# A change to a kernel

A Trainium2 kernel in raw Bass. Each change is traced through the code before it is run; then its result is given, and at the end why.

## The inputs

From the reference program:

~~~python
kernel_name = 'mk_adaln_d1_jaxref_r8_cde214'
_drawn_inputs = setup_inputs
def setup_inputs(seed: int=0):
    np.random.seed(seed)
    _w = jnp.asarray
    def _L0_attn_setup():
        import math
        import jax, jax.numpy as jnp
        import numpy as np
        N_HEADS = 16
        D_EMBED = 128
        key = jax.random.key(seed)
        ks = jax.random.split(key, 5)
        b, l, d = (2, 256, D_EMBED)
        return {'x': jax.random.normal(ks[0], (b, l, d), dtype=jnp.float32), 'w_in': jax.random.normal(ks[1], (3 * d, d), dtype=jnp.float32) * 0.02, 'b_in': jax.random.normal(ks[2], (3 * d,), dtype=jnp.float32) * 0.02, 'w_out': jax.random.normal(ks[3], (d, d), dtype=jnp.float32) * 0.02, 'b_out': jax.random.normal(ks[4], (d,), dtype=jnp.float32) * 0.02}
    _L0_attn_in = _L0_attn_setup()
    def _L0_ffn_setup():
        import jax, jax.numpy as jnp
        import numpy as np
        B, S, D, E, F = (2, 256, 128, 14, 256)
        key = jax.random.key(seed)
        k = jax.random.split(key, 4)
        h = jax.random.normal(k[0], (B, S, D), dtype=jnp.float32)
        router_w = jax.random.normal(k[1], (D, E), dtype=jnp.float32) * 0.02
        w1 = jax.random.uniform(k[2], (E, D, F), dtype=jnp.float32, minval=-1.0, maxval=1.0) * float(np.sqrt(6.0 / D))
        w2 = jax.random.uniform(k[3], (E, F, D), dtype=jnp.float32, minval=-1.0, maxval=1.0) * float(np.sqrt(6.0 / F))
        b1 = jnp.zeros((E, F), dtype=jnp.float32)
        b2 = jnp.zeros((E, D), dtype=jnp.float32)
        return {'h': h, 'router_w': router_w, 'w1': w1, 'b1': b1, 'w2': w2, 'b2': b2}
    _L0_ffn_in = _L0_ffn_setup()
    _L0_c = _w((lambda *s: np.random.randn(*s).astype(np.float32) * 0.05)(32, 128))
    _L0_wmod = _w((lambda *s: np.random.randn(*s).astype(np.float32) * 0.05)(128, 6 * 128) * 128 ** (-0.5))
    _d = {'L0_attn_x': _L0_attn_in['x'], 'L0_attn_w_in': _L0_attn_in['w_in'], 'L0_attn_b_in': _L0_attn_in['b_in'], 'L0_attn_w_out': _L0_attn_in['w_out'], 'L0_attn_b_out': _L0_attn_in['b_out'], 'L0_ffn_router_w': _L0_ffn_in['router_w'], 'L0_ffn_w1': _L0_ffn_in['w1'], 'L0_ffn_b1': _L0_ffn_in['b1'], 'L0_ffn_w2': _L0_ffn_in['w2'], 'L0_ffn_b2': _L0_ffn_in['b2'], 'L0_c': _L0_c, 'L0_wmod': _L0_wmod}
    _x0 = _d['L0_attn_x']
    _d['L0_attn_x'] = jax.random.normal(jax.random.fold_in(jax.random.key(seed), 1), (32, 256, 128), dtype=_x0.dtype)
    del _x0
    return _d
def setup_inputs(seed=0):
    import zlib
    import numpy as np
    out = dict(_drawn_inputs(seed))
    spreads = {'L0_ffn_b1': (0.0, 2.0), 'L0_ffn_b2': (0.0, 2.0)}
    factors = {'L0_attn_w_in': 4.175, 'L0_attn_b_in': 8.0, 'L0_attn_w_out': 4.152, 'L0_attn_b_out': 8.0}
    for name, (base, spread) in spreads.items():
        noise = np.random.default_rng([zlib.crc32(name.encode()), seed]).standard_normal(out[name].shape)
        drawn = base * np.exp(spread * noise) if base else spread * noise
        out[name] = jnp.asarray(drawn.astype(out[name].dtype))
    for name, factor in factors.items():
        out[name] = (out[name] * factor).astype(out[name].dtype)
    return out
~~~

## The kernel

This version passes the check below. Parts that the changes do not touch are left out, as marked.

~~~python
from contextlib import ExitStack
import concourse.bass as bass
from concourse import mybir
from concourse.alu_op_type import AluOpType as ALU
F32 = mybir.dt.float32
BF16 = mybir.dt.bfloat16
I32 = mybir.dt.int32
ACT = mybir.ActivationFunctionType
AX_X = mybir.AxisListType.X
ds = bass.ds
P = 128
D = 128
B = 32
L = 256
LT = L // P
T = B * LT
NTOK = B * L
H = 16
DH = D // H
E = 14
F = 256
FH = F // P
SCALE = float(DH) ** -0.5
# ... lines 24 to 27 left out
assert PAIRS * 4 == LT * H
Q_PART = [0, 1, 2, 0, 1, 0]
K_PART = [0, 0, 0, 1, 1, 2]
COMBOS = len(Q_PART)
# ... lines 32 to 38 stand in the diff
NT = T + E - 1
TURNS = NT // SLOTS
AT_W1, AT_W2, AT_OUT = 2, 4, 5
BUFS = 4
W1X = F + FH
X_CHUNKS = [(0, 1), (1, 2), (2, 4), (4, 8), (8, B)]
MODROWS = 5
MOD_GA, MOD_BIAS, MOD_SCALE, MOD_SHIFT, MOD_GB = range(MODROWS)
def need(eng, sem, value):
    if isinstance(value, int) and value <= 0:
        return
    eng.wait_ge(sem, value)
class Steps:
    def __init__(self, eng, sem, held):
        self.eng, self.sem, self.held, self.base, self.n = eng, sem, held, 0, 0
    def then(self, ins):
        self.after(self.did(ins))
# ... lines 56 to 59 left out
    def after(self, n, plain=False):
# ... lines 61 to 71 left out
class Batch:
    def __init__(self, i, k):
        self.i, self.k = i, k
        self.n = k if isinstance(i, int) and i == 0 else TURN * i + k
    def there(self):
        return not isinstance(self.n, int) or 0 <= self.n < B
    def ago(self, j):
        return Batch(self.i, self.k - j)
    def slot(self, ring):
        return self.k % ring
    def earlier(self, ring):
        assert TURN % ring == 0
        if isinstance(self.i, int) and self.i == 0:
            return self.k // ring
        return (TURN // ring) * self.i + self.k // ring
    def done(self, ahead=0):
        if isinstance(self.n, int):
            return min(self.n + 1 + ahead, B)
# ... lines 90 to 95 stand in the diff
    for k in range(PEELED):
        iteration(Batch(0, k))
    turns = (B - PEELED - 4) // TURN
    assert PEELED + 4 + TURN * turns == B
    if before_loop:
        before_loop()
    with eng.Fori(0, turns) as i:
        if steps:
            steps.enter(i, per_turn)
        for n in range(TURN):
            iteration(Batch(i, PEELED + n))
    if steps:
        steps.leave(turns)
    for k in range(PEELED + TURN * turns, B):
        iteration(Batch(0, k))
    drain()
def in_range(j):
    return not isinstance(j, int) or 0 <= j < NT
def over_tiles(eng, step, lag):
# ... lines 115 to 119 left out
    for j in range(TURNS * SLOTS, NT + lag):
        step(j, j % SLOTS, j // SLOTS)
def build_adaln_attention_moe(nc, x, w_qkv, b_qk, b_v, w_out, b_out, router_w, w1x, w2, b2, c_t, wmod,
                              ident, before, expert_row, first_row, tile_numbers, token_numbers, out):
    with ExitStack() as ctx:
        def sb(name, shape, dt=F32):
            return ctx.enter_context(nc.sbuf_tensor(name, shape, dt))
        def ps(name, shape, dt=F32):
            return ctx.enter_context(nc.psum_tensor(name, shape, dt))
        def sem(name):
            return ctx.enter_context(nc.semaphore(name))
        def dram(name, shape, dt=F32):
            return nc.dram_tensor(name, shape, dt, kind="Internal").ap()
        mod_rows = dram("mod_rows", (B, MODROWS * D))
        parts_dram = dram("parts_dram", (2, 2, 3, P, L), BF16)
        table = dram("table", (PAD_AT + P, ROW))
# ... lines 136 to 138 left out
        ident_s = sb("ident_s", [P, P])
# ... lines 140 to 147 left out
        b_out_s = sb("b_out_s", [B, D])
# ... lines 149 to 152 left out
        expert_s = sb("expert_s", [P, 3, E])
        c_s = sb("c_s", [P, B])
        silu_s = sb("silu_s", [P, 3, B])
        wmod_s = sb("wmod_s", [P, 6 * D])
        mod_s = sb("mod_s", [B, 6 * D])
        rows_out = sb("rows_out", [B, MODROWS, D])
        mod_tmp = sb("mod_tmp", [B, 3, 2 * D])
        shift_a = sb("shift_a", [P, B])
# ... lines 161 to 169 stand in the diff
        k_stack = [sb(f"k_stack{p}", [P, HALF, L], BF16) for p in range(2)]
        bn1 = sb("bn1", [P, LT, 6])
        bn2 = sb("bn2", [P, LT, 6])
        mv = sb("mv", [P, 2, LT, 2])
# ... lines 174 to 177 left out
        h_t = [sb(f"h_t{r}", [P, L]) for r in range(TURN)]
# ... lines 179 to 186 left out
        mod_b = [sb(f"mod_b{r}", [P, MODROWS, D]) for r in range(TURN)]
# ... lines 188 to 191 left out
        rows = [sb(f"rows{r}", [P, LT, ROW]) for r in range(3)]
        top = sb("top", [P, LT])
        below = sb("below", [P, LT, E])
        exp_l = sb("exp_l", [P, LT, E])
# ... lines 196 to 200 left out
        place_i = [sb(f"place_i{r}", [P, LT], I32) for r in range(3)]
        next_row = sb("next_row", [P, E])
        token_id = sb("token_id", [P, LT], I32)
        count_f = sb("count_f", [P, 8, E])
        count_i = sb("count_i", [P, 2, E], I32)
# ... lines 206 to 218 stand in the diff
        hid = sb("hid", [P, BUFS, FH, P])
        y_biased_s = sb("y_biased_s", [P, 2, D])
        y_gated_s = sb("y_gated_s", [P, 2, D])
        out_s = [out_room[:, s, :] for s in range(SLOTS)]
# ... lines 223 to 235 left out
        map_out = [side_a[0:1, n * NT:n * NT + NT] for n in range(2)]
# ... lines 237 to 244 left out
        x_loaded = [sem(f"x_loaded{n}") for n in range(len(X_CHUNKS))]
# ... lines 246 to 253 left out
        mod_b_loaded = [sem(f"mod_b_loaded{r}") for r in range(TURN)]
        pad_set = sem("pad_set")
        pad_stored = sem("pad_stored")
# ... lines 257 to 292 left out
        expl_ready = sem("expl_ready")
        hot_ready = sem("hot_ready")
        ranked = sem("ranked")
        counted = sem("counted")
        placed = sem("placed")
# ... lines 298 to 308 stand in the diff
        w1_ready = sem("w1_ready")
        hid_done = sem("hid_done")
        hid_ready = sem("hid_ready")
        y_done = sem("y_done")
# ... lines 313 to 321 left out
        def load_many(eng, row, at, n, low, high):
            return nc.values_load_multi_w_load_instructions(
                row[0:1, ds(at, n)], (eng.engine,), min_val=low, max_val=high,
                skip_runtime_bounds_check_because="counts and experts are bounded by the shapes")[1]
        def split_by(eng, steps, b):
            eng.wait_ge(qk_ready, b.done())
# ... lines 328 to 330 left out
            steps.then(eng.tensor_copy(parts[:, p, :, 0, :], qk[:, :, :]))
            steps.then(eng.tensor_tensor(rest[:, :, :], qk[:, :, :], parts[:, p, :, 0, :], ALU.subtract))
            steps.plain()
            steps.then(eng.tensor_copy(parts[:, p, :, 1, :], rest[:, :, :]))
            eng.tensor_tensor(parts[:, p, :, 2, :], rest[:, :, :], parts[:, p, :, 1, :], ALU.subtract).then_inc(parts_ready, 1)
        def load_stacks_by(eng, p, sides):
            for side in sides:
                to, part_of = ((q_stack, Q_PART), (k_stack, K_PART))[side]
                for n, part in enumerate(part_of):
                    src = parts_dram[p, side, part].rearrange("(c g) t -> c (g t)", g=HALF)
                    eng.dma_start(to[p][n:P:ROWS, :, :].rearrange("c g t -> c (g t)"), src).then_inc(stacked[p], 16)
        @block.sync
        def _(sp):
            steps = Steps(sp, sp_held, sp_held)
            sp.dma_start(c_s[:, :], c_t).then_inc(c_loaded, 16)
            def load_x(n):
                t = slice(LT * X_CHUNKS[n][0], LT * X_CHUNKS[n][1])
                sp.dma_start(x_s[:, t, :], x_tiles[:, t, :]).then_inc(x_loaded[n], 16)
            load_x(0)
            sp.dma_start(w_qkv_s[:, :, :], w_qkv).then_inc(w_qk_loaded, 16)
            load_x(1)
            sp.dma_start(w_out_s[:, :], w_out).then_inc(w_in_loaded, 16)
            sp.dma_start(b_out_s[:, :], b_out.broadcast_to([B, D])).then_inc(w_in_loaded, 16)
            sp.dma_start(router_s[:, :], router_w).then_inc(w_in_loaded, 16)
            load_x(2)
            def store_parts(b):
                p = b.slot(2)
                sp.wait_ge(parts_ready, b.done())
                sp.dma_start(parts_dram[p].rearrange("q s r t -> r (q s) t"),
# ... lines 360 to 365 stand in the diff
            store_parts(Batch(0, 1))
            load_stacks_by(sp, 1, (0, 1))
            sp.wait_ge(mod_ready, 1)
# ... lines 369 to 374 stand in the diff
                if b.ago(-2).there():
# ... lines 376 to 391 stand in the diff
                need(sp, out_stored[s], 16 * turn)
                sp.dma_start(rows_in[s][:, :], table[ds(rows_of_turn[s], P), :]).then_inc(rows_loaded[s], 16)
            rows_of_turn = []
            over_tiles(sp, load, 0)
            for s in range(SLOTS):
                sp.wait_ge(out_stored[s], 16 * len(range(s, NT, SLOTS)))
        @block.gpsimd
        def _(pool):
            steps = Steps(pool, pool_steps, pool_held)
            pool.memset(ones_s[:, :], 1.0).then_inc(consts_set, 1)
            pool.memset(minus_half[:, :], -0.5).then_inc(consts_set, 1)
# ... lines 403 to 410 stand in the diff
            def mod_row(b, r):
                return mod_b[b.slot(TURN)][:, r:r + 1, :].broadcast_to([P, LT, D])
            def root(count):
                pool.wait_ge(stats, count)
                var = mv[:, :, :, 1:2].rearrange("p k t o -> p (k t o)")
                steps.then(pool.tensor_tensor(rstd[:, 0, :], var, eps_s[:, :], ALU.add))
                pool.tensor_tensor(rstd[:, 1, :], rstd[:, 0, :], minus_half[:, :], ALU.pow).then_inc(rstd_ready, 1)
            def normalise_x(b):
                x_b = x_s[:, ds(LT * b.n, LT), :]
                pool.tensor_tensor(centred1[:, :, :], x_b, mv[:, 0, :, 0:1].broadcast_to([P, LT, D]), ALU.subtract).then_inc(centred, 1)
                pool.wait_ge(rstd_ready, b.n + 1)
                pool.wait_ge(centred, b.done())
                root_of = rstd[:, 1, 0:LT].rearrange("p (t o) -> p t o", o=1).broadcast_to([P, LT, D])
                pool.tensor_tensor(xhat1[b.slot(2)][:, :, :], centred1[:, :, :], root_of, ALU.mult).then_inc(xhat1_ready, 1)
            def attention_rows(b):
                pool.wait_ge(inverted, b.done())
                need(pool, att_turned, b.n)
                def each_head(v):
                    return v.rearrange("p (n o) -> p n o", o=1).broadcast_to([P, LT * H, DH])
                pool.tensor_tensor(att[:, :, :].rearrange("p t (h d) -> p (t h) d", d=DH), each_head(exp_sum[:, b.slot(2), :]),
                                   each_head(inverse[:, :]), ALU.mult).then_inc(att_ready, 1)
            def gate(b):
                pool.wait_ge(mod_b_loaded[b.slot(TURN)], 16 * b.earlier(TURN) + 16)
                need(pool, projected, b.n)
                pool.tensor_tensor(w_gated[:, :], w_out_s[:, :], mod_b[b.slot(TURN)][:, MOD_GA, :], ALU.mult).then_inc(gated, 1)
            def add_bias(b):
                x_b = x_s[:, ds(LT * b.n, LT), :]
                pool.tensor_tensor(x_b, x_b, mod_row(b, MOD_BIAS), ALU.add).then_inc(biased, 1)
            def modulate2(b):
                pool.wait_ge(xhat2_ready, b.done())
                steps.then(pool.tensor_tensor(h_scaled[:, :, :], xhat2[:, :, :], mod_row(b, MOD_SCALE), ALU.mult))
# ... lines 442 to 448 stand in the diff
                                   batch_s[:, :].rearrange("p (t o) -> p t o", o=1), ALU.add)
                steps.then(pool.tensor_tensor(token_id[:, :], token_id[:, :], batch_s[:, :], ALU.add))
# ... lines 451 to 456 stand in the diff
                    pool.indirect_dma_start(table, bass.IndirectOffsetOnAxis(ap=place_i[r][:, t:t + 1], axis=0),
                                            rows[r][:, t, :], None).then_inc(scattered[r], 16)
            for n in range(3):
                root(n + 1)
                normalise_x(Batch(0, n))
            pool.wait_ge(w_in_loaded, 16 * LOADS_IN)
            def load_late(b):
                if b.n == 0:
                    t = slice(LT * X_CHUNKS[4][0], LT * X_CHUNKS[4][1])
                    pool.dma_start(x_s[:, t, :], x_tiles[:, t, :]).then_inc(x_loaded[4], 16)
                if b.n == 1:
                    pool.dma_start(w1x_s[:, :, :], w1x).then_inc(w_moe_loaded, 16)
                if b.n == 2:
# ... lines 470 to 477 stand in the diff
                root(b.n + 4)
                if b.ago(1).there():
                    attention_rows(b.ago(1))
                if b.ago(2).there():
                    modulate2(b.ago(2))
# ... lines 483 to 487 left out
                    add_bias(b.ago(1))
                if b.ago(-3).there():
                    normalise_x(b.ago(-3))
                if b.ago(3).there():
# ... lines 492 to 503 stand in the diff
                scatter(last)
            over_batches(pool, iteration, drain, steps, TURN * STEPS_POOL)
            def store(j, s, turn):
                pool.wait_ge(out_ready, j + 1)
                steps.plain()
                pool.indirect_dma_start(out_rows, bass.IndirectOffsetOnAxis(ap=rows_in[s][:, ID:ROW].bitcast(I32), axis=0),
# ... lines 510 to 512 left out
        def _(act):
# ... lines 514 to 517 left out
            act.dma_start(ident_s[:, :], ident).then_inc(w_qk_loaded, 16)
# ... lines 519 to 529 left out
            def take_att(b):
                act.wait_ge(att_turned, b.done())
                need(act, opt_t_ready, b.n)
                act.copy(att_t[:, :], att_p).then_inc(att_t_ready, 1)
            def router_exp(b):
                act.wait_ge(below_ready, b.done())
                act.activation(exp_l[:, :, :], below[:, :, :], ACT.Exp).then_inc(expl_ready, 1)
            def iteration(b):
# ... lines 538 to 542 left out
                        take_att(b.ago(1))
            def drain():
                last = Batch(0, B - 1)
                router_exp(last.ago(2))
# ... lines 547 to 552 stand in the diff
            act.dma_start(before_f[:, :], before).then_inc(w_in_loaded, 16)
            act.dma_start(expert_s[:, :, :], expert_row.broadcast_to([P, 3 * E])).then_inc(w_in_loaded, 16)
            act.dma_start(tile_no[:, :], tile_numbers).then_inc(w_in_loaded, 16)
            act.dma_start(token_id[:, :], token_numbers).then_inc(w_in_loaded, 16)
            act.dma_start(next_row[:, :], first_row.broadcast_to([P, E])).then_inc(w_in_loaded, 16)
# ... lines 558 to 560 left out
            over_batches(act, iteration, drain)
            def gelu(j, s, turn):
# ... lines 563 to 566 left out
                if in_range(j - AT_W1):
# ... lines 568 to 570 left out
                    for f in range(FH):
                        last = act.activation(hid[:, k % BUFS, f, :], hidden[k % 2][:, f * P:f * P + P], ACT.Gelu,
# ... lines 573 to 576 left out
        def _(pe):
# ... lines 578 to 580 left out
            for n in range(2):
                last = pe.matmul(scores[:, 1, n * 512:n * 512 + B], wmod_s[:, n * D:n * D + D], silu, start=True, stop=True)
            last.then_inc(mod_done, 1)
            for n in range(2):
                last = pe.matmul(scores[0:B, 0, n * 512:n * 512 + 3 * D], silu, wmod_s[:, n * 3 * D:(n + 1) * 3 * D], start=True, stop=True)
            last.then_inc(mod_done, 1)
            def turn_x(b):
                pe.wait_ge(xhat1_ready, b.done())
# ... lines 589 to 593 left out
            def project_q(b):
                pe.wait_ge(h_ready, b.done())
# ... lines 596 to 598 left out
            def project_k(b):
                pe.matmul(side_b[:, L:2 * L], w_qk_s[:, 1, :], h_t[b.slot(TURN)][:, :], start=True, stop=True).then_inc(qk_done, 1)
            def score(b, i):
# ... lines 602 to 606 left out
                for j in range(2):
                    for e in range(2):
                        r = slice(64 * e, 64 * e + 64)
                        at = e * 512 + j * L
# ... lines 611 to 613 left out
            def turn_att(b):
                pe.wait_ge(att_ready, b.done())
                pe.wait_ge(h_ready, b.done(3))
# ... lines 617 to 621 left out
            def project_v(b):
                pe.wait_ge(att_t_ready, b.done())
                pe.matmul(v_p, w_qkv_s[:, 2, :], h_t[b.slot(TURN)][:, :], start=True, stop=True).then_inc(v_done, 1)
            def project_out(b):
                pe.wait_ge(opt_t_ready, b.done())
                pe.wait_ge(gated, b.done())
# ... lines 628 to 630 left out
            def turn_h2(b):
                pe.wait_ge(h2_ready, b.done())
                pe.wait_ge(qk_ready, b.done(4))
                if not b.ago(-4).there():
                    need(pe, counted, b.n)
                for t in range(LT):
                    last = pe.transpose(h2_turn[:, t * P:t * P + P], rows[b.slot(3)][:, t, H2:H2 + D], ident_s[:, :])
                last.then_inc(h2_turned, 1)
            def route(b):
                pe.wait_ge(h2_t_ready, b.done())
                for t in range(LT):
                    last = pe.matmul(logit_p[:, t * E:t * E + E], h2_t[:, t * P:t * P + P], router_s[:, :], start=True, stop=True)
                last.then_inc(logits_done, 1)
            def rank(b):
                pe.wait_ge(hot_ready, b.done())
# ... lines 646 to 657 left out
            def iteration(b):
# ... lines 659 to 677 left out
                if b.ago(2).there():
                    turn_h2(b.ago(2))
                if b.ago(1).there():
                    project_v(b.ago(1))
                score(b, 7)
                if b.ago(2).there():
                    route(b.ago(2))
            def drain():
# ... lines 686 to 696 stand in the diff
                rank(last)
# ... lines 698 to 704 stand in the diff
            experts = []
            def tile(j, s, turn):
                if s == 0:
                    experts[:] = load_many(pe, expert_late, SLOTS * turn, SLOTS, 0, E - 1)
                if in_range(j):
                    pe.wait_ge(rows_loaded[s], 16 * turn + 16)
                    need(pe, x_t_ready, j - 1)
                    pe.transpose(turned[s % 2], rows_in[s][:, H2:H2 + D], ident_s[:, :]).then_inc(x_turned, 1)
# ... lines 713 to 721 left out
                if in_range(j - AT_W2):
# ... lines 723 to 725 left out
                    for f in range(FH):
                        last = pe.matmul(expert_out[k % 2], hid[:, k % BUFS, f, :], w2_s[:, ds(experts[s], 1), f, :],
# ... lines 728 to 731 left out
        def _(dve):
# ... lines 733 to 737 left out
            steps.then(dve.tensor_scalar(silu_s[:, 0, :], silu_s[:, 0, :], 1.0, None, ALU.add))
            steps.then(dve.reciprocal(silu_s[:, 1, :], silu_s[:, 0, :]))
            dve.tensor_tensor(silu_s[:, 2, :], c_s[:, :], silu_s[:, 1, :], ALU.mult).then_inc(silu_done, 1)
# ... lines 741 to 749 left out
            def stats_x(b):
                if isinstance(b.n, int):
                    dve.wait_ge(x_loaded[next(n for n, c in enumerate(X_CHUNKS) if c[0] <= b.n < c[1])], 16)
                sums_of_rows(lambda t: x_row(b, t), bn1, "x")
            def stats_x2(b):
                dve.wait_ge(x2_ready, b.done())
                steps.plain()
                sums_of_rows(lambda t: x2_row(b, t), bn2, "rows")
            def means(of_x, of_rows, taken=0):
                if of_x:
                    need(dve, xhat1_ready, taken)
                    steps.after(step["x"], plain=True)
                    for t in range(LT):
                        last = dve.bn_aggr(mv[:, 0, t, :], bn1[:, t, :])
                if of_rows:
                    steps.after(step["rows"], plain=True)
                    for t in range(LT):
                        last = dve.bn_aggr(mv[:, 1, t, :], bn2[:, t, :])
                last.then_inc(stats, 1)
            def normalise_x2(b, count):
                dve.wait_ge(rstd_ready, count)
                need(dve, h2_ready, b.n)
                for t in range(LT):
                    last = dve.tensor_scalar(xhat2[:, t, :], x2_row(b, t), mv[:, 1, t, 0:1], rstd[:, 1, LT + t:LT + t + 1],
                                             ALU.subtract, ALU.mult)
                last.then_inc(xhat2_ready, 1)
            def make_h(b):
                dve.wait_ge(xhat1_turned, b.done())
                dve.tensor_scalar(h_t[b.slot(TURN)][:, :], xhat_p, scale_a[:, ds(b.n, 1)], shift_a[:, ds(b.n, 1)],
                                  ALU.mult, ALU.add).then_inc(h_ready, 1)
            def take_qk(b):
                dve.wait_ge(qk_done, b.done())
                need(dve, parts_ready, b.n)
                dve.tensor_tensor(qk[:, :, :], side_b[:, :].rearrange("p (s t) -> p s t", s=2),
                                  b_qk_s[:, :].rearrange("p (s o) -> p s o", o=1).broadcast_to([P, 2, L]), ALU.add).then_inc(qk_ready, 1)
            def row_max(b, i):
                dve.wait_ge(scored, PAIRS * b.n + i + 1)
                t, g = i // 4, i % 4 * 2
                to = neg_max[:, b.slot(2), t * H:t * H + H].rearrange("p (e g) -> p e g", e=2)[:, :, g:g + 2]
                dve.tensor_reduce(to, scores[:, (PAIRS * b.k + i) % RING, :].rearrange("p (e j m) -> p e j m", e=2, j=2),
                                  AX_X, ALU.max, negate=True).then_inc(maxed, 1)
            def invert_sums(b):
                dve.wait_ge(exped, PAIRS * b.n + PAIRS)
                need(dve, att_ready, b.n)
                dve.reciprocal(inverse[:, :], exp_sum[:, b.slot(2), :]).then_inc(inverted, 1)
            def weigh_values(b):
                dve.wait_ge(v_done, b.done())
                dve.scalar_tensor_tensor(out=opt_t[:, :], in0=v_p, scalar=b_v_s[:, 0:1], in1=att_t[:, :],
                                         op0=ALU.add, op1=ALU.mult).then_inc(opt_t_ready, 1)
            def take_h2(b):
                dve.wait_ge(h2_turned, b.done())
                need(dve, logits_done, b.n)
                dve.tensor_copy(h2_t[:, :], h2_turn).then_inc(h2_t_ready, 1)
            def residual(b):
                dve.wait_ge(projected, b.done())
                dve.wait_ge(biased, b.done())
                r = b.slot(3)
                need(dve, scattered[r], 16 * LT * b.earlier(3))
                dve.tensor_tensor(rows[r][:, :, X2:X2 + D], x2_p.rearrange("p (t d) -> p t d", t=LT),
                                  x_s[:, ds(LT * b.n, LT), :], ALU.add).then_inc(x2_ready, 1)
# ... lines 810 to 814 left out
            def highest(b):
                dve.wait_ge(logits_done, b.done())
                step["top"] = steps.did(dve.tensor_reduce(top[:, :], logits, AX_X, ALU.max))
            def compare(b):
                steps.after(step["top"])
                dve.tensor_tensor(below[:, :, :], logits, bcast(top[:, :]), ALU.subtract).then_inc(below_ready, 1)
            def candidates(b):
                dve.wait_ge(below_ready, b.done())
# ... lines 823 to 830 left out
            def find_place(b):
                dve.wait_ge(ranked, b.done())
                step["place"] = steps.did(dve.tensor_tensor(place[:, 0], rank_p[:, 0:LT * E].rearrange("p (t e) -> p t e", t=LT),
                                                            per_tile(next_row[:, :]), ALU.add))
            def own_place(b):
                steps.after(step["place"])
                dve.tensor_tensor(next_row[:, :], next_row[:, :], total_p, ALU.add).then_inc(counted, 1)
                step["own"] = steps.did(dve.tensor_tensor(place[:, 1], place[:, 0], one_hot[:, 0:LT, :], ALU.mult))
            def note_place(b):
                steps.after(step["own"])
                dve.tensor_reduce(place_i[b.slot(3)][:, :], place[:, 1], AX_X, ALU.max).then_inc(placed, 1)
            def weigh(b):
                dve.wait_ge(expl_ready, b.done())
                step["weight"] = steps.did(dve.tensor_reduce(weight[:, 0, :], exp_l[:, :, :], AX_X, ALU.add))
            def invert_weight(b):
                steps.after(step["weight"])
                need(dve, weighted, b.n)
                dve.reciprocal(weight[:, 1, :], weight[:, 0, :]).then_inc(weighed, 1)
# ... lines 849 to 853 left out
            dve.tensor_scalar(b_qk_s[:, 0:1], b_qk_s[:, 0:1], SCALE, None, ALU.mult).then_inc(weights_scaled, 1)
            for n in range(2):
                dve.tensor_scalar(w_qk_s[:, n, :].rearrange("p (e d g) -> p e d g", e=2, d=DH),
                                  w_qkv_s[:, n, :].rearrange("p (e g d) -> p e d g", e=2, g=HALF),
                                  (SCALE, 1.0)[n], None, ALU.mult).then_inc(weights_scaled, 1)
            dve.wait_ge(weights_scaled, 3)
            dve.wait_ge(mod_done, 1)
            dve.tensor_copy(shift_a[:, :], scores[:, 1, 0:B])
            steps.then(dve.tensor_scalar(scale_a[:, :], scores[:, 1, 512:512 + B], 1.0, None, ALU.add))
            make_h(Batch(0, 0))
            stats_x(Batch(0, 1))
            means(True, False)
# ... lines 866 to 870 left out
            def take_mod():
                dve.wait_ge(mod_done, 2)
                for n in range(2):
                    dve.tensor_copy(mod_s[:, n * 3 * D:(n + 1) * 3 * D], scores[0:B, 0, n * 512:n * 512 + 3 * D]).then_inc(mod_taken, 1)
            def modulate():
                dve.wait_ge(mod_taken, 2)
                for n, chunk in enumerate((2, 5)):
                    g = mod_s[:, chunk * D:chunk * D + D]
                    w = slice(n * D, n * D + D)
                    steps.then(dve.tensor_scalar(mod_tmp[:, 0, w], g, 0.0, 2.0, ALU.is_ge, ALU.mult))
                    steps.then(dve.tensor_scalar(mod_tmp[:, 1, w], g, -1.0, None, ALU.mult))
                    steps.then(dve.tensor_tensor(mod_tmp[:, 2, w], mod_tmp[:, 1, w], g, ALU.max))
                    steps.then(dve.tensor_scalar(mod_tmp[:, 1, w], mod_tmp[:, 2, w], 0.25, None, ALU.max))
                    steps.then(dve.tensor_scalar(mod_tmp[:, 2, w], mod_tmp[:, 0, w], -1.0, None, ALU.add))
                    steps.then(dve.tensor_tensor(rows_out[:, (0, 4)[n], :], mod_tmp[:, 1, w], mod_tmp[:, 2, w], ALU.mult))
                dve.tensor_tensor(rows_out[:, 1, :], rows_out[:, 0, :], b_out_s[:, :], ALU.mult)
                dve.tensor_scalar(rows_out[:, 2, :], mod_s[:, 4 * D:5 * D], 1.0, None, ALU.add)
# ... lines 888 to 892 left out
            stats_x(Batch(0, 2))
            means(True, False)
            dve.wait_ge(w_in_loaded, 16 * LOADS_IN)
            modulate()
# ... lines 897 to 902 stand in the diff
                if routed.there():
                    highest(routed)
                if fresh.there():
                    stats_x(fresh)
# ... lines 907 to 914 left out
                if norm.there():
                    residual(norm)
                    stats_x2(norm)
                row_max(b, 2)
                if fresh.there() or norm.there():
                    means(fresh.there(), norm.there(), b.n + 3)
# ... lines 921 to 927 left out
                if norm.there():
                    normalise_x2(norm, b.n + 4)
                if tail.there():
                    invert_sums(tail)
                if routed.there():
                    weigh(routed)
                    invert_weight(routed)
# ... lines 935 to 937 left out
                row_max(b, 5)
                row_max(b, 6)
                if norm.there():
                    take_h2(norm)
# ... lines 942 to 947 stand in the diff
                highest(routed)
                compare(routed)
                candidates(routed)
# ... lines 951 to 980 stand in the diff
                highest(last)
                compare(last)
# ... lines 983 to 1023 stand in the diff
            dve.tensor_scalar(tile_row[:, 0:NT], map_out[1], float(PAD_AT), None, ALU.add).then_inc(map_ready, 1)
            dve.wait_ge(map_ready, 1)
            dve.wait_ge(w_moe_loaded, 48)
            now, late = [], []
            def tile(j, s, turn):
                if s == 0:
                    now[:] = load_many(dve, expert_now, SLOTS * turn, SLOTS, 0, E - 1)
                    late[:] = load_many(dve, expert_late, SLOTS * turn, SLOTS, 0, E - 1)
                n, k = j - AT_W2, (s - AT_W2) % SLOTS
                if in_range(n):
                    dve.wait_ge(y_done, n + 1)
                    dve.tensor_tensor(y_biased_s[:, k % 2, :], expert_out[k % 2],
                                      b2_s[:, ds(late[s], 1), :].rearrange("p o d -> p (o d)"), ALU.add).then_inc(y_biased, 1)
                if in_range(j):
                    need(dve, hid_ready, j - BUFS + 1)
                    dve.tensor_copy(w1_e[:, s % BUFS, :], w1x_s[:, ds(now[s], 1), :].rearrange("p o f -> p (o f)")).then_inc(w1_ready, 1)
                if in_range(n):
                    dve.wait_ge(y_biased, n + 1)
                    dve.tensor_tensor(y_gated_s[:, k % 2, :], y_biased_s[:, k % 2, :], rows_in[k][:, GW:GW + D],
                                      ALU.mult).then_inc(y_gated, 1)
                n, k = j - AT_OUT, (s - AT_OUT) % SLOTS
                if in_range(n):
                    dve.wait_ge(y_gated, n + 1)
                    dve.tensor_tensor(out_s[k][:, :], y_gated_s[:, k % 2, :], rows_in[k][:, X2:X2 + D], ALU.add).then_inc(out_ready, 1)
# ... lines 1048 to 1086 left out
    args.append(nc.dram_tensor("out_0_dram", (B, L, D), F32, kind="ExternalOutput").ap())
# ... lines 1088 to 1090 left out
~~~

## The check

Each version is built for the chip and then run in the instruction-level simulator with its race detector on. The run must end, and the outputs must be finite and agree with the reference within bounds. A version can fail by a data race, a semaphore race, a deadlock, NaN or inf, wrong values, a read of memory that it has not written, or a refusal by the build. The simulator fills memory that was never written with NaN and refuses most reads of bytes that still belong to an earlier tile.

## Change 1, to the kernel above

~~~diff
--- before.py
+++ after.py
@@ -32,7 +32,7 @@
 ROWS = 8
 ROOM = NTOK + P
 PAD_AT = E * ROOM
-H2, X2, GW, ID = 0, D, 2 * D, 3 * D
+X2, GW, H2, ID = 0, D, 2 * D, 3 * D
 ROW = 3 * D + 1
 NO_TOKEN = float(1 << 20)
 SLOTS = 16
@@ -90,6 +90,7 @@
         return self.n + 1 + ahead
 PEELED = 4
 TURN = 6
+PADS_AT = {0: range(0, 5), 1: range(5, 10), 2: range(10, E + 1)}
 STEPS_POOL = 6
 STEPS_DVE = 8
 def over_batches(eng, iteration, drain, steps=None, per_turn=0, before_loop=None):
@@ -161,9 +162,9 @@
         scale_a = sb("scale_a", [P, B])
         minus_half = sb("minus_half", [P, 2 * LT])
         eps_s = sb("eps_s", [P, 2 * LT])
-        zero_s = sb("zero_s", [P, 2])
+        gelu_first = sb("gelu_first", [P, 2])
         batch_s = sb("batch_s", [P, LT], I32)
-        pad_tile = sb("pad_tile", [P, ROW])
+        pad_tile = sb("pad_tile", [P, ROW - H2])
         x_s = sb("x_s", [P, T, D])
         out_room = sb("out_room", [P, SLOTS, D])
         q_stack = [sb(f"q_stack{p}", [P, HALF, L], BF16) for p in range(2)]
@@ -206,13 +207,15 @@
         tile_no = sb("tile_no", [NT, 2])
         x_room = x_s[:, :, :].rearrange("p t d -> p (t d)")
         in_expert = sb("in_expert", [NT, 3, E])
-        sums_of = sb("sums_of", [NT, 3, E])
-        map_p = sb("map_p", [NT, 3, E])
-        map_f = sb("map_f", [NT, 5])
+        below_it = sb("below_it", [NT, E, E])
+        tiles_below = sb("tiles_below", [NT, E, E])
+        sums_of = sb("sums_of", [NT, 4, E])
+        first_row_e = sb("first_row_e", [NT, E])
+        map_p = sb("map_p", [NT, 4, E])
+        map_f = sb("map_f", [NT, 8])
         expert_now = sb("expert_now", [1, (TURNS + 2) * SLOTS], I32)
         expert_late = sb("expert_late", [1, (TURNS + 2) * SLOTS], I32)
         tile_row = sb("tile_row", [1, (TURNS + 1) * SLOTS], I32)
-        end_row = sb("end_row", [1, 16], I32)
         rows_in = [x_room[:, s * ROW:s * ROW + ROW] for s in range(SLOTS)]
         x_t = sb("x_t", [P, BUFS, P])
         w1_e = sb("w1_e", [P, BUFS, W1X])
@@ -298,11 +301,9 @@
         weighed = sem("weighed")
         weighted = sem("weighted")
         scattered = [sem(f"scattered{r}") for r in range(3)]
-        ends_ready = sem("ends_ready")
         map_set = sem("map_set")
         map_turned = sem("map_turned")
         map_ready = sem("map_ready")
-        tails_padded = sem("tails_padded")
         rows_loaded = [sem(f"rows_loaded{s}") for s in range(SLOTS)]
         x_turned = sem("x_turned")
         x_t_ready = sem("x_t_ready")
@@ -360,6 +361,7 @@
                              parts[:, p].rearrange("r q s t -> r (q s) t")).then_inc(parts_stored, 16)
                 sp.wait_ge(parts_stored, 16 * b.n + 16)
                 steps.plain()
+            sp.wait_ge(pad_set, 2)
             sp.wait_ge(stacks_set, 4)
             store_parts(Batch(0, 0))
             load_stacks_by(sp, 0, (0,))
@@ -369,6 +371,9 @@
             sp.dma_start(mod_rows, rows_out[:, :, :].rearrange("b r d -> b (r d)")).then_inc(mod_stored, 16)
             load_x(3)
             sp.wait_ge(mod_stored, 16)
+            def pad_front(b):
+                for e in PADS_AT.get(b.n, ()) if isinstance(b.n, int) else ():
+                    sp.dma_start(table[ROOM * e:ROOM * e + P, H2:ROW], pad_tile[:, :]).then_inc(pad_stored, 16)
             def iteration(b):
                 r = b.slot(TURN)
                 sp.dma_start(mod_b[r][:, :, :], mod_rows[ds(b.n, 1), :].broadcast_to([P, MODROWS * D])).then_inc(mod_b_loaded[r], 16)
@@ -376,16 +381,11 @@
                     store_parts(b.ago(-2))
                     sp.wait_ge(scored, PAIRS * b.n + PAIRS)
                     load_stacks_by(sp, b.slot(2), (0, 1))
+                pad_front(b)
             over_batches(sp, iteration, lambda: None)
-            sp.wait_ge(ends_ready, 1)
-            sp.wait_ge(pad_stored, 16)
-            ends = load_many(sp, end_row, 0, E, 0, E * ROOM)
-            for e in range(E):
-                sp.dma_start(table[ds(ends[e], P), :], pad_tile[:, :]).then_inc(tails_padded, 16)
+            sp.wait_ge(map_ready, 1)
             for r in range(3):
                 sp.wait_ge(scattered[r], 16 * LT * len(range(r, B, 3)))
-            sp.wait_ge(tails_padded, 16 * E)
-            sp.wait_ge(map_ready, 1)
             def load(j, s, turn):
                 if s == 0:
                     rows_of_turn[:] = load_many(sp, tile_row, SLOTS * turn, SLOTS, 0, PAD_AT)
@@ -403,8 +403,8 @@
             pool.memset(eps_s[:, :], EPS).then_inc(consts_set, 1)
             pool.memset(one_hot[:, :, :], 0.0).then_inc(consts_set, 1)
             pool.memset(batch_s[:, :], L).then_inc(consts_set, 1)
-            pool.memset(pad_tile[:, 0:ID], 0.0).then_inc(pad_set, 1)
-            pool.memset(pad_tile[:, ID:ROW].bitcast(I32), int(NO_TOKEN)).then_inc(pad_set, 1)
+            pool.memset(pad_tile[:, 0:ID - H2], 0.0).then_inc(pad_set, 1)
+            pool.memset(pad_tile[:, ID - H2:ROW - H2].bitcast(I32), int(NO_TOKEN)).then_inc(pad_set, 1)
             for stack in (q_stack[1], k_stack[1]):
                 pool.memset(stack[:, :, :], 0.0).then_inc(stacks_set, 1)
             pool.wait_ge(consts_set, SETS)
@@ -442,7 +442,6 @@
                 pool.tensor_tensor(rows[b.slot(3)][:, :, H2:H2 + D], h_scaled[:, :, :], mod_row(b, MOD_SHIFT),
                                    ALU.add).then_inc(h2_ready, 1)
             def scatter(b):
-                pool.wait_ge(placed, b.done())
                 pool.wait_ge(weighed, b.done())
                 r = b.slot(3)
                 pool.tensor_tensor(rows[r][:, :, ID:ROW].bitcast(I32), token_id[:, :].rearrange("p (t o) -> p t o", o=1),
@@ -451,6 +450,9 @@
                 pool.tensor_tensor(rows[r][:, :, GW:GW + D], mod_row(b, MOD_GB),
                                    weight[:, 1, :].rearrange("p (t o) -> p t o", o=1).broadcast_to([P, LT, D]),
                                    ALU.mult).then_inc(weighted, 1)
+                if isinstance(b.n, int) and b.n == 0:
+                    pool.wait_ge(pad_stored, 16 * (E + 1))
+                pool.wait_ge(placed, b.done())
                 pool.wait_ge(weighted, b.done())
                 steps.plain()
                 for t in range(LT):
@@ -470,8 +472,6 @@
                     pool.dma_start(w2_s[:, :, :, :], w2).then_inc(w_moe_loaded, 16)
                 if b.n == 3:
                     pool.dma_start(b2_s[:, :, :], b2.broadcast_to([P, E * D])).then_inc(w_moe_loaded, 16)
-                    pool.wait_ge(pad_set, 2)
-                    pool.dma_start(table[PAD_AT:PAD_AT + P, :], pad_tile[:, :]).then_inc(pad_stored, 16)
             def iteration(b):
                 if isinstance(b.n, int):
                     load_late(b)
@@ -492,12 +492,12 @@
                     scatter(b.ago(3))
             def drain():
                 last = Batch(0, B - 1)
+                root(B + 4)
+                modulate2(last.ago(1))
                 attention_rows(last)
                 gate(last)
                 add_bias(last)
-                root(B + 4)
                 scatter(last.ago(2))
-                modulate2(last.ago(1))
                 root(B + 5)
                 modulate2(last)
                 scatter(last.ago(1))
@@ -547,6 +547,8 @@
                 take_att(last)
                 router_exp(last.ago(1))
                 router_exp(last)
+                act.wait_ge(expl_ready, B)
+                act.activation(gelu_first[:, :], exp_l[:, 0, 0:2], ACT.Gelu)
             act.wait_ge(b_qk_turned, 32)
             act.dma_start(b_qk_s[:, :], b_qk_dram).then_inc(w_qk_loaded, 16)
             act.dma_start(b_v_s[:, :], b_v.rearrange("o d -> d o")).then_inc(w_qk_loaded, 16)
@@ -686,11 +688,11 @@
                 last = Batch(0, B - 1)
                 project_out(last.ago(1))
                 rank(last.ago(2))
+                turn_h2(last.ago(1))
                 turn_att(last)
+                route(last.ago(1))
                 project_v(last)
-                turn_h2(last.ago(1))
                 project_out(last)
-                route(last.ago(1))
                 rank(last.ago(1))
                 turn_h2(last)
                 route(last)
@@ -698,7 +700,7 @@
             over_batches(pe, iteration, drain)
             pe.wait_ge(map_set, 1)
             for n in range(2):
-                last = pe.matmul(map_out[n], map_f[:, 3 + n:4 + n], ident_s[0:NT, 0:NT], start=True, stop=True)
+                last = pe.matmul(map_out[n], map_f[:, 6 + n:7 + n], ident_s[0:NT, 0:NT], start=True, stop=True)
             last.then_inc(map_turned, 1)
             pe.wait_ge(map_ready, 1)
             pe.wait_ge(w_moe_loaded, 48)
@@ -897,6 +899,17 @@
             dve.wait_ge(xhat1_ready, 3)
             steps.plain()
             dve.tensor_copy(before_s[:, :], before_f[:, :])
+            dve.tensor_scalar(next_row[:, :], next_row[:, :], float(P), None, ALU.add)
+            def prepare_map():
+                e_row = expert_s[0:NT, 1, :]
+                of_e = e_row.rearrange("p (e o) -> p e o", o=1).broadcast_to([NT, E, E])
+                than_e = e_row.rearrange("p (o e) -> p o e", o=1).broadcast_to([NT, E, E])
+                dve.tensor_tensor(below_it[:, :, :], of_e, than_e, ALU.is_gt)
+                dve.tensor_scalar(first_row_e[:, :], expert_s[0:NT, 2, :], float(P), None, ALU.add)
+                dve.memset(sums_of[:, 0, :], 1.0)
+                steps.then(dve.tensor_copy(sums_of[:, 1, :], e_row))
+                for v in (expert_now, expert_late, tile_row):
+                    steps.then(dve.memset(v[:, :], 0))
             def iteration(b):
                 ahead, fresh = b.ago(-2), b.ago(-3)
                 tail, norm, routed = b.ago(1), b.ago(2), b.ago(3)
@@ -942,6 +955,9 @@
                 if tail.there():
                     weigh_values(tail)
                 row_max(b, 7)
+            def before_loop():
+                dve.wait_ge(x_loaded[4], 16)
+                prepare_map()
             def drain():
                 last = Batch(0, B - 1)
                 routed = last.ago(2)
@@ -951,30 +967,30 @@
                 choose(routed)
                 mark(routed)
                 norm = last.ago(1)
-                invert_sums(last)
                 residual(norm)
                 stats_x2(norm)
                 means(False, True)
                 find_place(routed)
                 own_place(routed)
                 note_place(routed)
+                normalise_x2(norm, B + 4)
+                invert_sums(last)
                 weigh(routed)
                 invert_weight(routed)
-                normalise_x2(norm, B + 4)
+                take_h2(norm)
                 weigh_values(last)
-                take_h2(norm)
-                residual(last)
-                stats_x2(last)
-                means(False, True)
                 highest(norm)
                 compare(norm)
                 candidates(norm)
                 choose(norm)
                 mark(norm)
-                normalise_x2(last, B + 5)
+                residual(last)
+                stats_x2(last)
+                means(False, True)
                 find_place(norm)
                 own_place(norm)
                 note_place(norm)
+                normalise_x2(last, B + 5)
                 weigh(norm)
                 invert_weight(norm)
                 take_h2(last)
@@ -983,41 +999,34 @@
                 candidates(last)
                 choose(last)
                 mark(last)
+                weigh(last)
+                invert_weight(last)
                 find_place(last)
                 own_place(last)
                 note_place(last)
-                weigh(last)
-                invert_weight(last)
-            over_batches(dve, iteration, drain, steps, TURN * STEPS_DVE, lambda: dve.wait_ge(x_loaded[4], 16))
+            over_batches(dve, iteration, drain, steps, TURN * STEPS_DVE, before_loop)
             first_e = expert_s[:, 2, :]
             dve.wait_ge(counted, B)
-            dve.tensor_copy(end_row[:, 0:E], next_row[0:1, :]).then_inc(ends_ready, 1)
-            steps.then(dve.tensor_tensor(count_f[:, 0, :], next_row[:, :], first_e, ALU.subtract))
-            steps.then(dve.tensor_scalar(count_i[:, 0, :], count_f[:, 0, :], float(P - 1), None, ALU.add))
+            steps.then(dve.scalar_tensor_tensor(out=count_i[:, 0, :], in0=next_row[:, :], scalar=float(P - 1 - P), in1=first_e,
+                                                op0=ALU.add, op1=ALU.subtract))
             steps.then(dve.tensor_scalar(count_i[:, 1, :], count_i[:, 0, :], P.bit_length() - 1, None, ALU.arith_shift_right))
-            steps.then(dve.tensor_copy(count_f[:, 2, :], count_i[:, 1, :]))
-            at, shift = 2, 1
-            while shift < E:
-                to = {2: 3, 3: 4, 4: 3}[at]
-                dve.tensor_copy(count_f[:, to, 0:shift], count_f[:, at, 0:shift])
-                steps.then(dve.tensor_tensor(count_f[:, to, shift:E], count_f[:, at, shift:E], count_f[:, at, 0:E - shift], ALU.add))
-                at, shift = to, 2 * shift
-            steps.then(dve.tensor_tensor(count_f[:, 5, :], count_f[:, at, :], count_f[:, 2, :], ALU.subtract))
-            steps.then(dve.tensor_scalar(count_f[:, 6, :], count_f[:, 5, :], -float(P), None, ALU.mult))
-            dve.tensor_tensor(sums_of[:, 2, :], count_f[0:NT, 6, :], first_e[0:NT], ALU.add)
-            dve.memset(sums_of[:, 0, :], 1.0)
-            dve.tensor_copy(sums_of[:, 1, :], expert_s[0:NT, 1, :])
-            tile = tile_no[:, 1:2].broadcast_to([NT, E])
-            dve.tensor_tensor(in_expert[:, 0, :], tile, count_f[0:NT, 5, :], ALU.is_ge)
-            steps.then(dve.tensor_tensor(in_expert[:, 1, :], tile, count_f[0:NT, at, :], ALU.is_ge))
+            steps.then(dve.tensor_copy(count_f[:, 0, :], count_i[:, 1, :]))
+            dve.tensor_scalar(sums_of[:, 3, :], next_row[0:NT, :], -float(P + PAD_AT), None, ALU.add)
+            tiles = count_f[0:NT, 0, :].rearrange("p (o e) -> p o e", o=1).broadcast_to([NT, E, E])
+            steps.then(dve.tensor_tensor(tiles_below[:, :, :], below_it[:, :, :], tiles, ALU.mult))
+            steps.then(dve.tensor_reduce(count_f[0:NT, 1, :], tiles_below[:, :, :], AX_X, ALU.add))
+            steps.then(dve.tensor_tensor(count_f[0:NT, 2, :], count_f[0:NT, 1, :], count_f[0:NT, 0, :], ALU.add))
+            dve.scalar_tensor_tensor(out=sums_of[:, 2, :], in0=count_f[0:NT, 1, :], scalar=-float(P), in1=first_row_e[:, :],
+                                     op0=ALU.mult, op1=ALU.add)
+            tile = tile_no[:, 1:2].rearrange("p (a o) -> p a o", o=1).broadcast_to([NT, 2, E])
+            steps.then(dve.tensor_tensor(in_expert[:, 0:2, :], tile, count_f[0:NT, 1:3, :], ALU.is_ge))
             steps.then(dve.tensor_tensor(in_expert[:, 2, :], in_expert[:, 0, :], in_expert[:, 1, :], ALU.subtract))
-            steps.then(dve.tensor_tensor(map_p[:, :, :], in_expert[:, 2:3, :].broadcast_to([NT, 3, E]), sums_of[:, :, :], ALU.mult))
-            steps.then(dve.tensor_reduce(map_f[:, 0:3], map_p[:, :, :], AX_X, ALU.add))
-            dve.tensor_copy(map_f[:, 3:4], map_f[:, 1:2])
-            steps.then(dve.tensor_tensor(map_p[:, 0, 0:1], tile_no[:, 0:1], map_f[:, 0:1], ALU.mult))
-            dve.tensor_tensor(map_f[:, 4:5], map_p[:, 0, 0:1], map_f[:, 2:3], ALU.add).then_inc(map_set, 1)
-            for v in (expert_now, expert_late, tile_row):
-                steps.then(dve.memset(v[:, :], 0))
+            steps.then(dve.tensor_tensor(map_p[:, :, :], in_expert[:, 2:3, :].broadcast_to([NT, 4, E]), sums_of[:, :, :], ALU.mult))
+            steps.then(dve.tensor_reduce(map_f[:, 0:4], map_p[:, :, :], AX_X, ALU.add))
+            dve.tensor_copy(map_f[:, 6:7], map_f[:, 1:2])
+            steps.then(dve.scalar_tensor_tensor(out=map_f[:, 4:5], in0=map_f[:, 0:1], scalar=tile_no[:, 0:1], in1=map_f[:, 2:3],
+                                                op0=ALU.mult, op1=ALU.add))
+            dve.tensor_tensor(map_f[:, 7:8], map_f[:, 4:5], map_f[:, 3:4], ALU.min).then_inc(map_set, 1)
             dve.wait_ge(map_turned, 1)
             dve.tensor_copy(expert_now[:, 0:NT], map_out[0])
             dve.tensor_copy(expert_late[:, AT_W2:NT + AT_W2], map_out[0])
~~~

### Trace

1. The hunks.
- Row layout becomes X2=0, GW=128, H2=256, ID=384; ROW=385.
- PADS_AT: pads 0..14 over batches 0, 1, 2.
- zero_s is replaced by gelu_first; pad_tile shrinks to [128,129].
- New below_it, tiles_below, first_row_e; sums_of, map_p get 4 rows, map_f 8 columns; end_row goes.
- Semaphores ends_ready, tails_padded go.
- SP waits pad_set 2; pad_front writes table[ROOM*e : +128, H2:ROW] and increments pad_stored; the tail padding goes; map_ready is waited before scattered.
- Pool memsets re-indexed; scatter waits on placed later, and on pad_stored 240 at batch 0; the old pad DMA goes; drain reordered.
- ACT drain gains a Gelu on exp_l.
- PE drain reordered; map matmuls read map_f columns 6, 7.
- DVE: next_row += 128; prepare_map before the loop; drain reordered; map arithmetic rewritten.

2. Pad counts. 5+5+5=15 DMAs, 16*15=240=16*(E+1). PEELED=4, so batches 0..2 have integer n. e=14 gives ROOM*14=PAD_AT, rows up to PAD_AT+128, the table's size. Can the wait at 240 be met early? 240 is the full total, so it needs every completion. scatter(0) runs in Pool's peeled iteration 3 with integer n. SP iteration 2 needs scored 24 and parts of batch 4, none behind scatter(0), so no cycle arises. pad_tile is written before SP reads it through `sp.wait_ge(pad_set, 2)`.

3. Map arithmetic. Taking first_e = ROOM*e (its values come from outside the printed code), next_row = ROOM*e+128+c. count_i = next_row - 1 - first_e = c+127, as before; the shift gives ceil(c/128). below_it[e,e'] = e>e', so the reduce gives the exclusive prefix, and row 2 the inclusive one. map_f[4] = tile_no[0] + first+128 - 128*prefix, with tile_no[0] used as in the old `tile_no[:, 0:1] * map_f[:, 0:1]`. For a tile in expert e, map_f[3] = next_row - 128 - PAD_AT, and `tile_row = map_out[1] + PAD_AT` undoes that offset; map_f[4] carries the same offset only if tile_no[0] holds 128j - PAD_AT, which the passing code also needs, since it adds PAD_AT to the same sum. Unused tiles give min(0,0)+PAD_AT, the pad block.

4. Which rows does a tile load? With c=200: tile 0 at first+128, tile 1 at min(first+256, first+200) = first+200, rows up to first+327, all scattered; 56 tokens repeat across two tiles. With c=50: one tile at min(first+128, first+50) = first+50, so 78 rows lie in the front pad and 50 are tokens. With c=0: no tile.

5. Which columns of a pad row are written? The new DMA is `table[ROOM * e:ROOM * e + P, H2:ROW]`, columns 256..384. The old ones wrote `table[..., :]` from a full-width zero tile. Columns 0..255 (X2, GW) of pad rows are written by nothing: scatters start at first+128. The load is `sp.dma_start(rows_in[s][:, :], table[ds(rows_of_turn[s], P), :])`, all 385 columns.

6. Is a pad row ever loaded? NT = 64+13 = 77. All 77 tiles are used only if the ceilings sum to 77 with counts summing to 8192, which needs a total shortfall of 77*128-8192 = 1664 over 14 experts, an average of 119 out of at most 127. With fractional parts spread out the sum is near 64+7 = 71, leaving about six tiles at PAD_AT. A skewed router with any expert under 128 tokens also loads pad rows. So some load reads table[PAD_AT:PAD_AT+128, 0:256], never written. The simulator fills such memory with NaN.

7. Following those bytes. H2 is zero, so the transpose and both matmuls stay finite. Then `y_gated = y_biased * rows_in[k][:, GW:GW + D]` is NaN on pad partitions, and `out_s = y_gated + rows_in[k][:, X2:X2 + D]` likewise. The store indexes by ID = 1<<20; its bounds handling is in lines 510 to 512, left out, and the passing version carries the same ID on pad rows, which must not land among 8192 rows. Per-partition operations keep the NaN off real tokens. The output is thus clean, but unwritten memory is read by the DMA and NaN is produced on the way by DVE; the check lists both as failures. The unwritten read comes first in time, and it is a DMA copy that moves the fill; the NaN enters arithmetic at y_gated.

8. Repeated tokens. Tiles 0 and 1 of step 4 both scatter the same out rows from two indirect DMAs. `store` waits only on out_ready; no printed wait on out_stored lies between neighbours. The Trainium skill, "DMA: Bandwidth & Descriptors", states that two DMAs through one queue are not ordered. Values are equal, yet two unordered writes to one DRAM row are a possible race. Partial last tiles are the rule, so this overlap comes at the store of the first expert's last tile, early in tile order, before the pad tiles near j=71. The remainder of `store` is left out. The old code's scatters also share one destination tensor with disjoint rows; here rows truly coincide.

9. The Gelu. `act.wait_ge(expl_ready, B)` orders it after the last exp; DVE only reads exp_l afterwards; gelu_first has no printed reader. zero_s has no printed use; lines left out cannot be checked.

10. next_row += 128 follows `wait_ge(w_in_loaded, 16 * LOADS_IN)`. Its first reader is find_place(0) in iteration 3, behind many steps.after waits on later DVE instructions, which complete after it. In the tail, sums_of rows 3 and 2 are each followed by a steps.then before map_p reads them, and map_f[6] precedes steps.then and map_set.

11. Drains. DVE means(norm) feeds Pool root(B+4), which feeds normalise_x2, modulate2(30), PE turn_h2(30), take_h2(30), route(30), highest(30). invert_sums(31) follows normalise_x2 and feeds attention_rows, which follows modulate2(30): consistent. PE turn_att(31) precedes route(30); weigh_values(31) needs project_v after route(30), which needs take_h2(30), earlier on DVE. invert_weight(30) needs weighted 30 from scatter(29), issued before root(B+5). No cycle. rows slot of 30 was cleared by residual's wait on scattered. route(30) overwrites logit_p after take_h2(30), which is behind DVE's reads for 29.

12. Removed SP waits: ends_ready, pad_stored, tails_padded. Loads remain ordered after pads through scattered, which follows Pool's wait at 240.

13. Weighing. Two faults stand. The half-written pad rows are loaded for any realistic count, and give an unwritten read and NaN in y_gated; an expert under 128 tokens brings this forward to an early tile. The duplicate stores are a race that depends on unprinted lines and on timing of equal values. The pad fault follows from printed lines on every schedule and ranks first. The copy moves the fill, and the DVE multiply consumes it as NaN. Forecast: failure by NaN on the way, with an unwritten-read report and a store race as the alternatives, and a pass if only outputs are examined.

Verdict before the run: it produces NaN or inf (chance of passing: 36 in 100).

### Result

The version failed with a data race.

~~~text
RaceCondition: Single-core race (core 0)
WRITE(out_0_dram) without proper synchronization with prior op WRITE(out_0_dram) that updates out_stored4 to 16, but this WRITE only waited on out_stored4 >= 0. Both are SDMA packets (numbered per (queue, engine) ring, over the whole run, in the order their producers registered them): prior is packet #72 on SWDGE queue 0 (qPoolDynamic) engine 9; current is packet #73 on SWDGE queue 0 (qPoolDynamic) engine 0: different SDMA engines of one queue, and nothing but a waited semaphore orders packets across engines. Remedy: wait the earlier DMA's semaphore before issuing the later one, or keep every  [cut]
Prior Instruction I-1687 :  PL DMACopy out=[dt.float32@out_0_dram_set:[[128, 8192], [1, 128]]] in=[dt.float32@out_room_set+512:[[2048, 128], [1, 128]], dt.int32@x_s_set+1924:[[8192, 128], [1, 1]], R[Pool_val_8191_1685]] queue=qPoolDynamic mode=Copy oob_is_err=False cce_op=AluOpType.bypass single_packet=False ant_dge_precooked=False  update:S[out_stored4]+=16
Current Instruction I-1692 :  PL DMACopy out=[dt.float32@out_0_dram_set:[[128, 8192], [1, 128]]] in=[dt.float32@out_room_set+640:[[2048, 128], [1, 128]], dt.int32@x_s_set+2309:[[8192, 128], [1, 1]], R[Pool_val_8191_1690]] queue=qPoolDynamic mode=Copy oob_is_err=False cce_op=AluOpType.bypass single_packet=False ant_dge_precooked=False  update:S[out_stored5]+=16
~~~

## Trying a fix

Step 8 found this fault: packets #72 and #73, from stores of slots 4 and 5, sit on engines 9 and 0, with `out_stored4` awaited only at 0. Each store must await its predecessor's full count; overlap lies only between neighbours, so removing the `ALU.min` is unnecessary.

~~~diff
--- before.py
+++ after.py
@@ -506,4 +506,5 @@
             def store(j, s, turn):
                 pool.wait_ge(out_ready, j + 1)
+                need(pool, out_stored[s - 1], 16 * turn + (16 if s else 0))
                 steps.plain()
                 pool.indirect_dma_start(out_rows, bass.IndirectOffsetOnAxis(ap=rows_in[s][:, ID:ROW].bitcast(I32), axis=0),
~~~

Slot s > 0 awaits 16 * turn + 16 of slot s - 1; slot 0 awaits 16 * turn of slot 15. Pool itself issues each next increment later, so the counts are exact, no wait closes a cycle, and successive stores form a chain. The main risk is the fault from steps 5 to 7: pad rows lack columns 0 to 255, and NaN may be reported once the race is gone. If only stored rows matter, the run passes. Chance of passing: 68 in 100.

The patched version produced NaN or inf.

~~~text
NonfiniteError: table has 32768 nan elements, 66.49350649350649%
~~~

### A second try, on top of the first

The first try's fault is gone, and the one it hid, found in steps 5 to 7, now shows. 32768 is 128 rows by 256 columns, and 256 of 385 columns is 66.49 percent: one whole load of `table` at `PAD_AT` whose columns 0 to 255 hold the fill. `pad_front` writes only `H2:ROW`, yet `rows_in[s][:, :]` takes all of `ROW`, and `min(0, 0) + PAD_AT` sends unused tiles there. Experts under 128 tokens would meet it in the front pads. The repair must write X2 and GW of all 15 pads before they are loaded. The zeros in `pad_tile[:, 0:D]` can serve as source three times, which needs no SBUF, whereas widening `pad_tile` does. The awaited total becomes 48 * (E + 1).

~~~diff
--- before.py
+++ after.py
@@ -374,5 +374,6 @@
             def pad_front(b):
                 for e in PADS_AT.get(b.n, ()) if isinstance(b.n, int) else ():
-                    sp.dma_start(table[ROOM * e:ROOM * e + P, H2:ROW], pad_tile[:, :]).then_inc(pad_stored, 16)
+                    for at, width in ((X2, D), (GW, D), (H2, ROW - H2)):
+                        sp.dma_start(table[ROOM * e:ROOM * e + P, at:at + width], pad_tile[:, 0:width]).then_inc(pad_stored, 16)
             def iteration(b):
                 r = b.slot(TURN)
@@ -452,5 +453,5 @@
                                    ALU.mult).then_inc(weighted, 1)
                 if isinstance(b.n, int) and b.n == 0:
-                    pool.wait_ge(pad_stored, 16 * (E + 1))
+                    pool.wait_ge(pad_stored, 48 * (E + 1))
                 pool.wait_ge(placed, b.done())
                 pool.wait_ge(weighted, b.done())
~~~

Three writes of 128, 128 and 129 columns cover all 385 of each pad. They are 45 DMAs, so 720 is the full total, and Pool awaits it before the first scatter; `scattered` carries that order to the loads. The source slices are zeros already behind `pad_set`, and the destinations are disjoint. Pad rows then match the old ones. What remains is a fault past the first pad load that has not shown yet, which seems unlikely. Chance of passing: 88 in 100.

The patched version passed the check.

The last run confirms the two tries together on the check; the first try's run showed only the race gone, and the patched version was not run on a chip. That every store adds 16 to its slot's semaphore and that Pool takes the tiles in order rests on lines left out; the race message shows the 16 for slots 4 and 5. In the second try, "The source slices are zeros" holds for the first 128 columns; the third slice also carries `NO_TOKEN` in its last column, as the pad rows need. The patch cures both faults for the check. It gives up overlap between neighbouring stores, including disjoint ones, and the narrower pad write. "Each store must await" is too strong: tile starts that never overlap, set in the map arithmetic, would also do.

## Why change 1 failed

The Trainium skill, "DMA: Bandwidth & Descriptors", decides the race: sharing a queue does not order the writes of two DMAs to the same bytes; a wait on the first one's completion semaphore before the second is issued does. Before the change, disjoint tile starts protected `store`. The second rule is the check's: memory never written is NaN, and a load that covers it fails even if its rows are never stored. The full-width pad tile had met it. Both stores carry one token through one expert, so a chip likely keeps the same value in either order (not run).

On a chip. Only the checker objects to this; by the code and the pages no harm to the result on a chip follows (not run).

The trace in hindsight. Steps 4 and 8 found the overlap with correct numbers. Step 13 ranked it second: "a race that depends on unprinted lines and on timing of equal values". The check fails two writes to the same row that nothing orders, whatever their timing or values, and the overlap arises for any expert with over 128 tokens and a partial last tile.

Step 8 had already placed it "before the pad tiles near j=71", and the runs agree: the NaN report came only once the stores were ordered. For such a late tile the code forces that order: `need(sp, out_stored[s], 16 * turn)` holds the load of tile 71 (slot 7, turn 4) until tile 55 is stored, and Pool issues that store after the stores of tiles 4 and 5.

Steps 5 and 6 were right about the pad rows. The second run's report names `table` itself, so the check stopped at the fill there and not at the multiply that step 7 follows. The patched version passed once the pads were written in full.

To carry over. When a change clamps or shifts tile start rows, check whether two tiles now hold the same destination index, and if so whether a semaphore wait lies between their scatter DMAs, equal values or not. When it narrows a write, compare it with the width of every later load. Rank two faults by the tile at which each is first met, using the waits that bound how far loads run ahead of stores.
